# A change to a kernel

A Trainium2 kernel in raw Bass for eight cores. Each change is traced through the code before it is run; then its result is given, and at the end why.

## The inputs

From the reference program:

~~~python
kernel_name = 'mk_seq_preln_d1_jaxref_1024_5c959d'
def setup_inputs(seed: int = 0):
    np.random.seed(seed)
    _w = jnp.asarray
    def _L0_attn_setup():
        import jax, jax.numpy as jnp
        import numpy as np
        B, S, D = (4, 2048, 1024)
        key = jax.random.key(seed)
        k1, k2, k3, k4 = jax.random.split(key, 4)
        scale = 1.0 / np.sqrt(D)
        x = jax.random.normal(k1, (B, S, D), dtype=jnp.float32)
        Wq = jax.random.normal(k2, (D, D), dtype=jnp.float32) * scale
        Wk = jax.random.normal(k3, (D, D), dtype=jnp.float32) * scale
        Wv = jax.random.normal(k4, (D, D), dtype=jnp.float32) * scale
        return {'x': x, 'Wq': Wq, 'Wk': Wk, 'Wv': Wv}
    _L0_attn_in = _L0_attn_setup()
    def _L0_ffn_setup():
        import jax, jax.numpy as jnp
        import numpy as np
        E = 8
        K = 2
        D = 1024
        F = 1024
        B, S = (2, 2048)
        key = jax.random.key(seed)
        ks = jax.random.split(key, 8)
        sc = 1.0 / np.sqrt(D)
        scf = 1.0 / np.sqrt(F)
        return {'x': jax.random.normal(ks[0], (B, S, D), dtype=jnp.float32), 'gate_w': jax.random.normal(ks[1], (D, E), dtype=jnp.float32) * sc, 'sw_gate': jax.random.normal(ks[2], (D, F), dtype=jnp.float32) * sc, 'sw_up': jax.random.normal(ks[3], (D, F), dtype=jnp.float32) * sc, 'sw_down': jax.random.normal(ks[4], (F, D), dtype=jnp.float32) * scf, 'ew_gate': jax.random.normal(ks[5], (E, D, F), dtype=jnp.float32) * sc, 'ew_up': jax.random.normal(ks[6], (E, D, F), dtype=jnp.float32) * sc, 'ew_down': jax.random.normal(ks[7], (E, F, D), dtype=jnp.float32) * scf}
    _L0_ffn_in = _L0_ffn_setup()
    _d = {
        "L0_attn_x": _L0_attn_in["x"],
        "L0_attn_Wq": _L0_attn_in["Wq"],
        "L0_attn_Wk": _L0_attn_in["Wk"],
        "L0_attn_Wv": _L0_attn_in["Wv"],
        "L0_ffn_gate_w": _L0_ffn_in["gate_w"],
        "L0_ffn_sw_gate": _L0_ffn_in["sw_gate"],
        "L0_ffn_sw_up": _L0_ffn_in["sw_up"],
        "L0_ffn_sw_down": _L0_ffn_in["sw_down"],
        "L0_ffn_ew_gate": _L0_ffn_in["ew_gate"],
        "L0_ffn_ew_up": _L0_ffn_in["ew_up"],
        "L0_ffn_ew_down": _L0_ffn_in["ew_down"],
    }
    _x0 = _d["L0_attn_x"]
    _d["L0_attn_x"] = jax.random.normal(jax.random.fold_in(jax.random.key(seed), 1), (8, 4096, 1024), dtype=_x0.dtype)
    del _x0
    return _d
~~~

## The kernel

This version passes the check below. Parts that the changes do not touch are left out, as marked.

~~~python
import contextlib
import numpy as np
import ml_dtypes
import concourse.bass as bass
import concourse.mybir as mybir
from concourse.bass_utils import run_bass_kernel_spmd
F32 = mybir.dt.float32
BF16 = mybir.dt.bfloat16
I32 = mybir.dt.int32
AF = mybir.ActivationFunctionType
OP = mybir.AluOpType
AX = mybir.AxisListType
D = 1024
S = 4096
NBIN = 512
TC = 512
NCH = S // TC
NTT = TC // 128
NE = 8
NXR = 12
BATCHES = ((0, 1, 2, 3), (4, 5, 6), (7,))
NBT = 4 * NTT
NYR = 6
EPS = 1e-5
GR = 256
NGRAN = 2 * S // GR + NE - 1
NPAIR = 15
NSHORT = NGRAN - 2 * NPAIR
PAD = 512
PLACES = []
for _i in range(NPAIR):
    PLACES.append((2 * _i, 4))
    if _i in (1, 3, 4, 6, 8, 9, 11, 13, 14):
        PLACES.append((2 * NPAIR + sum(1 for _p in PLACES if _p[1] == 2), 2))
NPL = len(PLACES)
TILE0 = [sum(_p[1] for _p in PLACES[:_s]) for _s in range(NPL + 1)]
assert 2 * TC * BATCHES[-1][0] > NE * (2 * GR - 1)
MC_K512, MC_EOFF, MC_REV, MC_E8, MC_GI = 0, 8, 16, 24, 32
MC_GH, MC_GL, MC_P, MC_NH = MC_GI + NGRAN, MC_GI + 2 * NGRAN, MC_GI + 3 * NGRAN, MC_GI + 3 * NGRAN + 1
MC_ALL = MC_NH + 1
def _host_consts():
# ... lines 42 to 46 left out
    h = NBIN // 2
    ceven = np.concatenate([Cre[:, :h], Cim[:, :h]], axis=1)
    codd = np.concatenate([Cre[:, h:], Cim[:, h:]], axis=1)
    n = np.arange(D // 2)
    A = (2.0 / D) * np.cos(2 * np.pi * np.outer(perm, n) / D)
    A[0, :] = 1.0 / D
    B = -(2.0 / D) * np.sin(2 * np.pi * np.outer(perm, n) / D)
    B[0, :] = (1.0 / D) * np.cos(np.pi * n)
    def pack(arr, kt):
        f = arr.shape[1]
        return np.ascontiguousarray(
            arr.reshape(kt, 128, f).transpose(1, 0, 2).reshape(128, kt * f))
# ... lines 59 to 84 left out
        "pay0": pay.reshape(128, -1),
        "t1init": t1,
        "zrows": bfa(np.zeros((PAD, D))),
    }
def _events():
    ev = []
    for c in range(NCH):
        s, n = c - 1, c + 1
        a = lambda *pieces: ev.extend((k, c, i) for k, i in pieces)
        b = (lambda *pieces: ev.extend((k, n, i) for k, i in pieces)) if n < NCH else (lambda *pieces: None)
        f = (lambda *pieces: ev.extend((k, s, i) for k, i in pieces)) if c else (lambda *pieces: None)
        r = f if any(s == g[-1] for g in BATCHES) else (lambda *pieces: None)
        ev.append(("begin", c, 0))
        a(("specA", 0))
        f(("inv", 0), ("inv", 1))
        a(("specB", 0))
        f(("nm2", 0), ("inv", 2))
        a(("prod", 0), ("scan", 0), ("g", 0))
        f(("nm2", 1), ("inv", 3))
        a(("specA", 1))
        f(("nm2", 2))
        a(("specB", 1), ("prod", 1), ("specA", 2), ("scan", 1), ("g", 1), ("specB", 2))
        f(("nm2", 3), ("tp2", 0), ("tp2", 1))
        a(("prod", 2), ("specA", 3))
        f(("tp2", 2), ("tp2", 3))
        a(("scan", 2), ("g", 2), ("specB", 3))
        f(("gate", 0))
        a(("prod", 3))
        f(("hid", 0))
        r(("soft", 0))
        a(("scan", 3))
        f(("hid", 1))
        a(("g", 3))
        f(("hid", 2))
        r(("top2", 0))
        if n < NCH:
            b(("st1", 0))
            f(("hid", 3))
            r(("prefix", 0))
            b(("st1", 1), ("nm1", 0))
            f(("hid", 4))
            b(("st1", 2), ("nm1", 1))
            f(("hid", 5))
            r(("place", 0))
            b(("st1", 3), ("nm1", 2))
            f(("hid", 6), ("hid", 7))
            b(("nm1", 3))
            f(("down", 0))
            b(("tp1", 0))
            f(("down", 1))
            b(("tp1", 1))
            f(("down", 2))
            b(("tp1", 2))
            f(("down", 3))
            b(("tp1", 3))
            ev.extend(("scat", i, 0) for i in {4: (0,), 5: (1, 2), 6: (3,)}.get(c, ()))
        else:
            f(("hid", 3))
            a(("inv", 0), ("inv", 1))
            f(("hid", 4), ("prefix", 0))
            a(("nm2", 0))
            f(("hid", 5))
            a(("inv", 2))
            f(("place", 0), ("first", 0))
            a(("nm2", 1), ("inv", 3))
            f(("hid", 6))
            a(("nm2", 2))
            f(("hid", 7))
            a(("nm2", 3))
            f(("down", 0))
            a(("tp2", 0))
            f(("down", 1))
            a(("tp2", 1))
            f(("down", 2))
            a(("tp2", 2))
            f(("down", 3))
            a(("tp2", 3), ("gate", 0))
            ev.extend(("scat", i, 0) for i in (4, 5, 6))
            ev.append(("early", c, 0))
            a(("soft", 0), ("top2", 0), ("hid", 0), ("hid", 1), ("prefix", 0), ("hid", 2), ("place", 0),
              ("scat", 0), ("meta", 0), ("hid", 3), ("meta", 1), ("hid", 4), ("meta", 2), ("hid", 5),
              ("meta", 3), ("hid", 6), ("hid", 7), ("down", 0), ("down", 1), ("down", 2), ("down", 3))
    return ev
EVENTS = _events()
class Tick:
    def __init__(self, sem):
        self.sem = sem
        self.n = 0
    def up(self, instr):
        self.n += 1
        instr.then_inc(self.sem, 1)
        return self.n
def _build():
    nc = bass.Bass("TRN2", target_bir_lowering=False, dynamic_dma_scratch_size=8192)
    x_d = nc.dram_tensor("x", [S, D], F32, kind="ExternalInput")
    y_d = nc.dram_tensor("y", [S + PAD, D], F32, kind="ExternalOutput")
    w_dr = [nc.dram_tensor(nm, [128, 8 * D], F32, kind="ExternalInput")
            for nm in ("wq", "wk", "wv")]
    gw_d = nc.dram_tensor("gw", [D, 8], F32, kind="ExternalInput")
    sw_dr = [nc.dram_tensor(nm, [128, 8 * D], F32, kind="ExternalInput")
             for nm in ("swg", "swu", "swd")]
    ew_dr = [nc.dram_tensor(nm, [NE * 128, 8 * D], F32, kind="ExternalInput")
             for nm in ("ewg", "ewu", "ewd")]
    cst_d = {nm: nc.dram_tensor(nm, list(sh), dt, kind="ExternalInput")
# ... lines 189 to 194 left out
    eb_d = [nc.dram_tensor(nm, [NE * 128, 8 * D], BF16, kind="Internal")
            for nm in ("ebg", "ebu", "ebd")]
    xl_d = nc.dram_tensor("xl", [S + PAD, D], BF16, kind="Internal")
    t1_d = nc.dram_tensor("t1", [NE * S + PAD, 2], I32, kind="Internal")
    stack = contextlib.ExitStack()
    first = contextlib.ExitStack()
    second = contextlib.ExitStack()
    def sbuf(name, cols, dt=BF16, of=stack):
        return of.enter_context(nc.sbuf_tensor(name, [128, cols], dt))
    psum = lambda name, cols: stack.enter_context(nc.psum_tensor(name, [128, cols], F32))
    sem = lambda name: stack.enter_context(nc.semaphore(name))
    IDENT = sbuf("IDENT", 128)
    TRI = sbuf("TRI", 128)
    ONES = sbuf("ONES", 128)
    GW = sbuf("GW", 64)
    METAC = sbuf("METAC", MC_ALL, F32)
    ZERO = sbuf("ZERO", 8, F32)
    PAY = sbuf("PAY", 4 * S // 128, I32)
    IDX = sbuf("IDX", 2 * S // 128, I32)
    TAB0 = sbuf("TAB0", 2 * TILE0[1], I32)
    XLNTB = sbuf("XLNTB", 8 * TC)
    XLN = sbuf("XLN", NTT * D)
    HU = sbuf("HU", 8 * TC)
    SSB = sbuf("SSB", TC)
    STATS = sbuf("STATS", 2 * 12, F32)
    AGGR = sbuf("AGGR", 16, F32)
    VE = sbuf("VE", 8, F32)
    RSTD = sbuf("RSTD", 8, F32)
    SHIFT = sbuf("SHIFT", 8, F32)
    CARRY = sbuf("CARRY", 8, F32)
    RT = [sbuf(f"RT{i}", NBT, F32) for i in range(5)]
    LOG, SECOND, HOT1, HOT2, RANK = (sbuf(nm, NBT * 8, F32) for nm in ("LOG", "SECOND", "HOT1", "HOT2", "RANK"))
    MASK = sbuf("MASK", NBT * 8)
    BASE = sbuf("BASE", NBT * 8 + 8, F32)
    TAKEN = sbuf("TAKEN", 9, F32)
    F8 = sbuf("F8", 8, F32)
    F1 = sbuf("F1", 1, F32)
    FIDX = sbuf("FIDX", 2, I32)
    M_sb = [sbuf(f"M{i}", 8 * D, of=first) for i in range(3)]
    AINV = sbuf("AINV", 4 * NBIN, of=first)
    BINV = sbuf("BINV", 4 * NBIN, of=first)
    XLNTA = sbuf("XLNTA", 8 * TC, of=first)
    KRE = sbuf("KRE", 2 * TC, of=first)
    KIM = sbuf("KIM", 2 * TC, of=first)
    VRE = sbuf("VRE", TC, of=first)
    VIM = sbuf("VIM", TC, of=first)
    QRE = sbuf("QRE", 2 * TC, of=first)
    QIM = sbuf("QIM", 2 * TC, of=first)
    PROD = sbuf("PROD", 8 * TC, of=first)
    MEM = sbuf("MEM", 2 * TC, F32, of=first)
    TMPV = sbuf("TMPV", TC, of=first)
    TMPP = sbuf("TMPP", TC, of=first)
    SH = sbuf("SH", 3 * 8 * D, of=first)
    X = sbuf("X", NXR * D, F32, of=first)
    first.close()
    RING = [sbuf(f"RING{i}", 8 * D, of=second) for i in range(5)]
    MB = [sbuf(f"MB{i}", NGRAN * 8, F32, of=second) for i in range(2)]
    ML = [sbuf(f"ML{i}", NGRAN, F32, of=second) for i in range(8)]
    M8 = [sbuf(f"M8_{i}", 8, F32, of=second) for i in range(6)]
    M1 = [sbuf(f"M1_{i}", 1, F32, of=second) for i in range(2)]
    WIDX = sbuf("WIDX", NGRAN, I32, of=second)
    TI4 = sbuf("TI4", NGRAN, I32, of=second)
    TI2 = sbuf("TI2", NGRAN, I32, of=second)
    TAB = sbuf("TAB", 2 * TILE0[-1], I32, of=second)
    RING.append(sbuf("RING5", 8 * D, of=second))
    XT1 = sbuf("XT1", 8 * TC, of=second)
    YR = [sbuf(f"YR{i}", D, F32, of=second) for i in range(NYR)]
    second.close()
    XT = (XLNTB, XT1)
    PA = psum("PA", 1024)
    PB = psum("PB", 1024)
    PCD = psum("PCD", 1024)
    PE2 = psum("PE2", 512)
    PTR = psum("PTR", 512)
    CH = (PCD[:, 0:512], PCD[:, 512:1024], PE2[:, :])
    PAIR = (PA, PB)
    TP2 = (PA[:, 0:512], PA[:, 512:1024], PB[:, 0:512], PB[:, 512:1024])
    TPX = (PTR[:, :], PE2[:, :])
# ... lines 273 to 280 left out
    t1_out = sem("t1_out")
# ... lines 282 to 288 left out
    pe_tp1 = sem("pe_tp1")
# ... lines 290 to 297 left out
    act_spec = sem("act_spec")
    act_xt1 = sem("act_xt1")
# ... lines 300 to 302 left out
    act_xln1 = sem("act_xln1")
# ... lines 304 to 321 left out
    dve_step = sem("dve_step")
    pool_rs1 = sem("pool_rs1")
    pool_rs2 = sem("pool_rs2")
    pool_g = sem("pool_g")
    pool_step = sem("pool_step")
    def xt(c, tl):
        s = (4 * c + tl) % NXR
        return X[:, s * D:(s + 1) * D]
    def xslot(tt):
        return XLN[:, tt * D:(tt + 1) * D]
    STAGE = ([X[:, (4 + k) * D:(5 + k) * D] for k in range(8)],
             [SH[:, 2 * k * D:2 * (k + 1) * D].bitcast(F32) for k in range(8)],
             [M_sb[2][:, 2 * k * D:2 * (k + 1) * D].bitcast(F32) for k in range(4)]
             + [AINV[:, :].bitcast(F32), BINV[:, :].bitcast(F32)]
             + [XLNTA[:, 2 * k * D:2 * (k + 1) * D].bitcast(F32) for k in range(2)])
    PROJ_PARTS = ((2, 2), (2, 2), (3, 2))
    WPM = ((XLNTB[:, :], HU[:, :]), (SH[:, 16 * D:20 * D], SH[:, 20 * D:24 * D]),
           (X[:, 8 * D:10 * D].bitcast(BF16), X[:, 10 * D:12 * D].bitcast(BF16)))
    TP2L = (PCD[:, 0:512], PCD[:, 512:1024], PE2[:, :], PCD[:, 0:512])
    def batch_of(c):
        i = next(i for i, g in enumerate(BATCHES) if c in g)
        return i, NTT * len(BATCHES[i]), BATCHES[i][0]
    def g_sem(gm):
        cn, m = gm // 4, gm % 4
        return (dve_g3, cn + 1) if m == 3 else (pool_g, cn * 3 + m + 1)
    def n_of(s):
        return PLACES[s][1] * 128
    def tab(s):
        return TAB0[:, :] if s == 0 else TAB[:, 2 * TILE0[s]:2 * TILE0[s + 1]]
    def tensor_prog(pe):
        def chain(out, parts, signal=None, last_needs=None):
            for k, (l, r) in enumerate(parts):
                if last_needs is not None and k == len(parts) - 1:
                    pe.wait_ge(*last_needs)
                i = pe.matmul(out, l, r, start=(k == 0), stop=(k == len(parts) - 1))
            if signal is not None:
                i.then_inc(signal, 1)
        def transposes(bank, tile, signal):
            to = bank.bitcast(BF16)
            for k in range(8):
                i = pe.transpose(to[:, k * 128:(k + 1) * 128],
                                 xslot(tile)[:, k * 128:(k + 1) * 128], IDENT[:, :])
            i.then_inc(signal, 1)
        def spec(cn, m, j):
            q = m * 6 + j
            if q >= 3 or cn:
                pe.wait_ge(act_spec, cn * 24 + q - 2)
            if q == 0:
                pe.wait_ge(act_xt1, cn * 4 + 4)
            w, part = ((1, 0), (1, 1), (0, 0), (2, 0), (2, 1), (0, 1))[j]
            col = (m // 2) * 512 + part * 256 + (m % 2) * 128
            chain(CH[j % 3],
                  [(M_sb[w][:, k * D + col:k * D + col + 128], XLNTA[:, k * TC:(k + 1) * TC])
                   for k in range(8)], pe_spec)
        def inverse(cn, tt):
            if tt == 0 and cn == 0:
                pe.wait_ge(cst_in["a_inv"], 16)
                pe.wait_ge(cst_in["b_inv"], 16)
            if tt == 0:
                pe.wait_ge(act_spec, cn * 24 + 24)
                pe.wait_ge(pool_g, cn * 3 + 3)
                pe.wait_ge(dve_g3, cn + 1)
# ... lines 384 to 390 left out
            for par in range(2):
                chain(pair[:, par * 512:(par + 1) * 512],
# ... lines 393 to 395 left out
                      pe_inv if par else None)
        def hidden(n, fm, wg, wu, src, cols):
            pair = PAIR[fm % 2]
            if fm >= 2:
                pe.wait_ge(act_silu, n - 1)
            chain(pair[:, 0:cols],
                  [(wg[:, k * D + fm * 128:k * D + (fm + 1) * 128], src[:, k * TC:k * TC + cols])
                   for k in range(8)], pe_h)
            if fm >= 2:
                pe.wait_ge(dve_hu, n - 1)
            chain(pair[:, 512:512 + cols],
                  [(wu[:, k * D + fm * 128:k * D + (fm + 1) * 128], src[:, k * TC:k * TC + cols])
                   for k in range(8)], pe_u)
        def down(acc, wd, tl, hu_all):
            for dh in range(2):
                chain(acc[:, dh * 512:(dh + 1) * 512],
                      [(HU[:, k * TC + tl * 128:k * TC + (tl + 1) * 128],
                        wd[:, k * D + dh * 512:k * D + (dh + 1) * 512]) for k in range(8)],
                      pe_down if dh else None, hu_all if dh == 0 else None)
        def tp1(cn, t):
            if not cn and not t:
                pe.wait_ge(cst_in["ident"], 16)
            pe.wait_ge(act_xln1, cn * 4 + t + 1)
            if cn or t:
                pe.wait_ge(act_xt1, cn * 4 + t)
            if t == 0 and cn >= 2:
                pe.wait_ge(dve_logit, cn - 1)
                if cn - 2 == BATCHES[batch_of(cn - 2)[0]][-1]:
                    pe.wait_ge(dve_pos, batch_of(cn - 2)[0] + 1)
            transposes(PTR[:, :], t, pe_tp1)
        for w in range(3):
            for par in range(2):
                if w == 0:
                    pe.wait_ge(cst_in["codd" if par else "ceven"], 16)
                pe.wait_ge(dve_wsum, 8 * w + 4 * (par + 1))
                for dm in range(8):
# ... lines 432 to 434 left out
                    chain(CH[i % 3],
                          [(WPM[w][par][:, k * D + dm * 128:k * D + (dm + 1) * 128],
                            PROD[:, par * 4 * NBIN + k * NBIN:par * 4 * NBIN + (k + 1) * NBIN])
                           for k in range(4)], pe_m)
        for t in range(NTT):
            tp1(0, t)
        pe.wait_ge(cst_in["tri"], 16)
        pe.wait_ge(cst_in["ones"], 16)
        pe.wait_ge(gw_in, 16)
        pe.wait_ge(act_m, 48)
        for kind, c, a in EVENTS:
            if kind == "specA":
                for j in range(3):
                    spec(c, a, j)
            elif kind == "specB":
                for j in range(3, 6):
                    spec(c, a, j)
            elif kind == "inv":
                inverse(c, a)
            elif kind == "tp1":
                tp1(c, a)
            elif kind == "tp2":
                pe.wait_ge(act_xln2, c * 4 + a + 1)
# ... lines 458 to 486 left out
            elif kind == "down":
# ... lines 488 to 491 left out
                else:
                    pe.wait_ge(dve_hu, c * 8 + 7 + a)
                down(PAIR[a % 2], SH[:, 16 * D:24 * D], a, (dve_hu, c * 8 + 8) if a == 0 else None)
        def tpx(s, t):
            i = TILE0[s] + t
            pe.wait_ge(row_in[t], 16 * (sum(1 for p in PLACES[:s] if p[1] > t) + 1))
            if i >= 2:
                pe.wait_ge(act_xtx, i - 1)
            else:
                pe.wait_ge(dve_pos, len(BATCHES))
            transposes(TPX[i % 2], t, pe_tpx)
        for t in range(PLACES[0][1]):
            tpx(0, t)
        for s in range(NPL):
            nt = PLACES[s][1]
            cols = n_of(s)
            for fm in range(8):
                n = NCH * 8 + s * 8 + fm
                if fm < 2:
                    if s == 0:
                        pe.wait_ge(dve_add, NCH * 4 - 1 + fm)
                    elif fm == 1 or PLACES[s - 1][1] == 4:
                        pe.wait_ge(dve_y, TILE0[s - 1] + 2 if fm == 0 else TILE0[s])
                if fm == 0:
                    pe.wait_ge(act_xtx, TILE0[s + 1])
                    pe.wait_ge(ring_in[3 * s % 6], 16 * (s // 2 + 1))
                    pe.wait_ge(ring_in[(3 * s + 1) % 6], 16 * (s // 2 + 1))
                hidden(n, fm, RING[3 * s % 6], RING[(3 * s + 1) % 6], XT[s % 2], cols)
                if s + 1 < NPL and fm >= 8 - PLACES[s + 1][1]:
                    tpx(s + 1, fm - 8 + PLACES[s + 1][1])
            pe.wait_ge(ring_in[(3 * s + 2) % 6], 16 * (s // 2 + 1))
            hu = NCH * 8 + s * 8
            for tl in range(nt):
                last = tl == nt - 1
                acc = PB if last else (PA if tl == 1 else PCD)
                if tl == 0 and s:
                    pe.wait_ge(dve_y, TILE0[s] - 1)
                elif tl == 2:
                    pe.wait_ge(dve_y, TILE0[s] + 1)
                if tl == 0:
                    pe.wait_ge(dve_hu, hu + 7)
                down(acc, RING[(3 * s + 2) % 6], tl, (dve_hu, hu + 8) if tl == 0 else None)
    def scalar_prog(act):
        def xt_copy(dest, bank, t, signal):
            act.copy(out=dest[:, :].rearrange("p (k n) -> p k n", n=TC)[:, :, t * 128:(t + 1) * 128],
                     in_=bank.bitcast(BF16).rearrange("p (k n) -> p k n", n=128)).then_inc(signal, 1)
        def tp1(cn, t):
            act.wait_ge(pe_tp1, cn * 4 + t + 1)
            xt_copy(XLNTA, PTR[:, :], t, act_xt1)
        def norm(cn, t, j, signal):
            act.activation(xslot(t), xt(cn, t), AF.Identity, bias=SHIFT[:, j:j + 1],
                           scale=RSTD[:, j:j + 1]).then_inc(signal, 1)
        def nm1(cn, t):
            if cn >= 2:
                act.wait_ge(pe_tp2, (cn - 2) * 4 + t + 1)
                act.wait_ge(xl_out[t], 16 * (cn - 1))
            elif cn:
                act.wait_ge(pe_tp1, t + 1)
            act.wait_ge(pool_rs1, cn * 4 + t + 1)
            norm(cn, t, t, act_xln1)
        def nm2(cn, t):
            if cn + 1 < NCH:
                act.wait_ge(pe_tp1, (cn + 1) * 4 + t + 1)
            else:
                act.wait_ge(pe_tp2, (cn - 1) * 4 + t + 1)
                act.wait_ge(xl_out[t], 16 * cn)
            act.wait_ge(pool_rs2, cn * 4 + t + 1)
            norm(cn, t, 4 + t, act_xln2)
        def spec_copy(cn, m, j):
            gm = cn * 4 + m
            b = (gm % 2) * TC
            dst = (KRE[:, b:b + TC], KIM[:, b:b + TC], QRE[:, b:b + TC],
                   VRE[:, :], VIM[:, :], QIM[:, b:b + TC])[j]
            act.wait_ge(pe_spec, cn * 24 + m * 6 + j + 1)
            if j == 0 and gm >= 2:
                act.wait_ge(dve_prod, 2 * gm - 2)
            if j == 2 and gm >= 2:
                act.wait_ge(*g_sem(gm - 2))
            if j == 3 and gm >= 1:
                act.wait_ge(dve_prod, 2 * gm)
            act.copy(out=dst, in_=CH[j % 3]).then_inc(act_spec, 1)
        def silu(n, fm, cols):
            act.wait_ge(pe_h, n + 1)
            if n:
                act.wait_ge(dve_hu, n)
            act.activation(SSB[:, 0:cols], PAIR[fm % 2][:, 0:cols], AF.Silu).then_inc(act_silu, 1)
        for i in range(48):
            w, par, dm = i // 16, i // 8 % 2, i % 8
            if i == 32:
                act.wait_ge(dve_wsum, 24)
            if w == 2 and dm % 4 == 3:
                nm1(0, 2 * par + dm // 4)
            act.wait_ge(pe_m, i + 1)
            act.copy(out=M_sb[w][:, dm * D + par * 512:dm * D + (par + 1) * 512],
                     in_=CH[i % 3]).then_inc(act_m, 1)
        for t in range(NTT):
            tp1(0, t)
        for kind, c, a in EVENTS:
            if kind == "specA":
                for j in range(3):
                    spec_copy(c, a, j)
            elif kind == "specB":
                for j in range(3, 6):
                    spec_copy(c, a, j)
            elif kind == "tp1":
                tp1(c, a)
            elif kind == "nm1":
                nm1(c, a)
            elif kind == "nm2":
                nm2(c, a)
            elif kind == "tp2":
                act.wait_ge(pe_tp2, c * 4 + a + 1)
                if a == 0 and c:
                    act.wait_ge(pe_u, c * 8)
                xt_copy(XLNTB, (TP2 if c < NCH - 1 else TP2L)[a], a, act_xt2)
            elif kind == "soft":
                b, nt, _ = batch_of(c)
                act.wait_ge(dve_soft, b + 1)
                act.activation(LOG[:, 0:8 * nt], LOG[:, 0:8 * nt], AF.Exp).then_inc(act_exp, 1)
            elif kind == "hid":
                silu(c * 8 + a, a, TC)
        def tpx(s, t):
            i = TILE0[s] + t
            act.wait_ge(pe_tpx, i + 1)
            if t == 0:
                act.wait_ge(pe_u, NCH * 8 + max(s - 1, 0) * 8)
            if s == 1 and t == 0:
                act.wait_ge(pe_down, NCH * 4)
                for k in range(NXR):
                    act.wait_ge(y_out[k], 16 * ((NCH * NTT - 1 - k) // NXR + 1))
            xt_copy(XT[s % 2], TPX[i % 2], t, act_xtx)
        for t in range(PLACES[0][1]):
            tpx(0, t)
        for s in range(NPL):
            for fm in range(8):
                silu(NCH * 8 + s * 8 + fm, fm, n_of(s))
                if s + 1 < NPL and fm >= 8 - PLACES[s + 1][1]:
                    tpx(s + 1, fm - 8 + PLACES[s + 1][1])
    def spectra(eng, tick, tmp, out, p, q, op, row, done):
        tick.up(eng.tensor_tensor(out, p[0], p[1], OP.mult))
        eng.wait_ge(tick.sem, tick.up(eng.tensor_tensor(tmp, q[0], q[1], OP.mult)))
        if row is not None:
            eng.wait_ge(tick.sem, tick.up(eng.tensor_tensor(out, out, tmp, op)))
            i = eng.tensor_tensor(out[0:1, :], row[0][0:1, :], row[1][0:1, :], OP.mult)
        else:
            i = eng.tensor_tensor(out, out, tmp, op)
        if done is not None:
            i.then_inc(done, 1)
        else:
            eng.wait_ge(tick.sem, tick.up(i))
    def query(eng, tick, tmp, cn, m, done):
        b = ((cn * 4 + m) % 2) * TC
        qre, qim = QRE[:, b:b + TC], QIM[:, b:b + TC]
        mre, mim = MEM[:, 0:TC], MEM[:, TC:2 * TC]
        eng.wait_ge(dve_scan, cn * 4 + m + 1)
        eng.wait_ge(act_spec, cn * 24 + m * 6 + 6)
        spectra(eng, tick, tmp, PROD[:, m * TC:(m + 1) * TC], (mre, qre), (mim, qim), OP.add,
                None if m else (mre, qre), None)
        spectra(eng, tick, tmp, PROD[:, (4 + m) * TC:(5 + m) * TC], (mim, qre), (mre, qim),
                OP.subtract, None if m else (mim, qim), done)
    def vector_prog(v):
        tick = Tick(dve_step)
        def fence(instr):
            v.wait_ge(dve_step, tick.up(instr))
        def w_sums(w):
            for op, par in ((OP.add, 0), (OP.subtract, 1)):
                for k in range(4):
                    if par == 0 and k % 2 == 0:
                        v.wait_ge(proj_in[w][k // 2], PROJ_PARTS[w][k // 2] * 16)
                    v.tensor_tensor(WPM[w][par][:, k * D:(k + 1) * D], STAGE[w][k], STAGE[w][k + 4],
                                    op).then_inc(dve_wsum, 1)
        def stats(x, j, signal):
            o = j % 2 * 12
            tick.up(v.bn_stats(STATS[:, o:o + 6], x[:, 0:512]))
            fence(v.bn_stats(STATS[:, o + 6:o + 12], x[:, 512:1024]))
            fence(v.bn_aggr(AGGR[:, j * 2:(j + 1) * 2], STATS[:, o:o + 12]))
            v.tensor_scalar(VE[:, j:j + 1], AGGR[:, 2 * j + 1:2 * j + 2], EPS, None,
                            OP.add).then_inc(signal, 1)
        def st1(cn, t):
            s = (4 * cn + t) % NXR
            v.wait_ge(x_in[s], 16 * ((4 * cn + t) // NXR + 1))
            stats(xt(cn, t), t, dve_var1)
        def products(cn, m):
            gm = cn * 4 + m
            b = (gm % 2) * TC
            kre, kim = KRE[:, b:b + TC], KIM[:, b:b + TC]
            vre, vim = VRE[:, :], VIM[:, :]
            v.wait_ge(act_spec, cn * 24 + m * 6 + 5)
            if m == 0 and cn:
                v.wait_ge(pe_inv, cn * 4)
            spectra(v, tick, TMPV[:, :], PROD[:, m * TC:(m + 1) * TC], (kre, vre), (kim, vim),
                    OP.subtract, None if m else (kre, vre), dve_prod)
            v.wait_ge(dve_prod, 2 * gm + 1)
            spectra(v, tick, TMPV[:, :], PROD[:, (4 + m) * TC:(5 + m) * TC], (kre, vim), (kim, vre),
                    OP.add, None if m else (kim, vim), dve_prod)
        def scan(cn, m):
            gm = cn * 4 + m
            v.wait_ge(dve_prod, 2 * gm + 2)
            if gm:
                v.wait_ge(*g_sem(gm - 1))
            for im in range(2):
                s = m + 4 * im
# ... lines 694 to 703 left out
        def inv_add(cn, tt):
            x = xt(cn, tt)
            pair = PAIR[tt % 2]
            v.wait_ge(pe_inv, cn * 4 + tt + 1)
            x2 = x.rearrange("p (h n) -> p h n", h=2)
            fence(v.tensor_tensor(x2, x2, pair[:, 0:512].unsqueeze(1).to_broadcast([128, 2, 512]),
                                  OP.add))
            tick.up(v.tensor_tensor(x[:, 0:512], x[:, 0:512], pair[:, 512:1024], OP.add))
            v.tensor_tensor(x[:, 512:1024], x[:, 512:1024], pair[:, 512:1024],
                            OP.subtract).then_inc(dve_inv, 1)
            v.wait_ge(dve_inv, cn * 4 + tt + 1)
            stats(x, 4 + tt, dve_var2)
        def mc(col, n=8):
            return METAC[:, col:col + n]
        def over_tiles(ap, nt):
            return ap.unsqueeze(1).to_broadcast([128, nt, 8])
        def over_experts(ap, nt):
            return ap.unsqueeze(2).to_broadcast([128, nt, 8])
        def te(ap, nt):
            return ap[:, 0:8 * nt].rearrange("p (t e) -> p t e", e=8)
        def logits(c):
            v.wait_ge(pe_gate, c + 1)
            o = (c - batch_of(c)[2]) * 32
            v.tensor_copy(LOG[:, o:o + 32], PTR[:, 0:32]).then_inc(dve_logit, 1)
        def soft(c):
            b, nt, _ = batch_of(c)
            v.wait_ge(dve_logit, c + 1)
            fence(v.tensor_reduce(RT[0][:, 0:nt], te(LOG, nt), AX.X, OP.max))
            v.tensor_tensor(te(LOG, nt), te(LOG, nt), over_experts(RT[0][:, 0:nt], nt),
                            OP.subtract).then_inc(dve_soft, 1)
        def one_hot(vals, top, out, nt):
            rank = te(RANK, nt)
            fence(v.tensor_reduce(top, te(vals, nt), AX.X, OP.max))
            fence(v.tensor_tensor(rank, te(vals, nt), over_experts(top, nt), OP.is_ge))
            fence(v.tensor_tensor(rank, rank, over_tiles(mc(MC_REV), nt), OP.mult))
            fence(v.tensor_reduce(RT[1][:, 0:nt], rank, AX.X, OP.max))
            fence(v.tensor_tensor(te(out, nt), over_tiles(mc(MC_REV), nt),
                                  over_experts(RT[1][:, 0:nt], nt), OP.is_equal))
# ... lines 742 to 781 left out
        def first_place(c):
            o = 8 * NTT * len(BATCHES[batch_of(c)[0]])
            p = METAC[:, MC_P:MC_P + 1]
            fence(v.tensor_scalar(TAKEN[:, 0:8], BASE[:, o:o + 8], 2.0 * GR, None, OP.is_ge))
            fence(v.tensor_tensor_scan(F8[:, :], TAKEN[:, 0:8], ZERO[:, :], 0.0, OP.add, OP.add))
            fence(v.tensor_scalar(F8[:, :], F8[:, :], 1.0, None, OP.is_equal))
            fence(v.tensor_tensor(TAKEN[:, 0:8], TAKEN[:, 0:8], F8[:, :], OP.mult))
            fence(v.tensor_tensor(F8[:, :], TAKEN[:, 0:8], mc(MC_E8), OP.mult))
            fence(v.tensor_reduce(F1[:, :], F8[:, :], AX.X, OP.add))
            tick.up(v.tensor_scalar(FIDX[:, 0:1], F1[:, :], 128.0, p, OP.mult, OP.add))
            v.tensor_scalar(FIDX[:, 1:2], F1[:, :], S / 4.0, p, OP.mult, OP.add).then_inc(dve_first, 1)
        def meta(part):
# ... lines 794 to 796 left out
            EP, XP, EO, PO, RR, IP, IR, T = (ML[i][:, :] for i in range(8))
            def b88(ap, ax):
                return ap.unsqueeze(ax).to_broadcast([128, 8, 8])
            def big(i):
                return MB[i][:, :].rearrange("p (g e) -> p g e", e=8)
            def bg(ap):
                return ap.unsqueeze(2).to_broadcast([128, NGRAN, 8])
            def be(ap):
                return ap.unsqueeze(1).to_broadcast([128, NGRAN, 8])
            if part == 0:
# ... lines 807 to 838 left out
            if part == 3:
# ... lines 840 to 857 left out
                v.tensor_scalar(TI2[:, :], XP, 0.5, p, OP.mult, OP.add).then_inc(dve_meta, 1)
        def hidden(n, fm, cols):
            v.wait_ge(act_silu, n + 1)
            v.wait_ge(pe_u, n + 1)
            v.tensor_tensor(HU[:, fm * TC:fm * TC + cols], SSB[:, 0:cols],
                            PAIR[fm % 2][:, 512:512 + cols], OP.mult).then_inc(dve_hu, 1)
        tick.up(v.memset(ZERO[:, :], 0.0))
        tick.up(v.memset(TAKEN[:, :], 0.0))
# ... lines 866 to 903 left out
        for s in range(NPL):
# ... lines 905 to 907 left out
            for tl in range(nt):
# ... lines 909 to 911 left out
                if i == 0:
                    for k in range(NXR):
                        v.wait_ge(y_out[k], 16 * ((NCH * NTT - 1 - k) // NXR + 1))
                if tl == 0:
                    v.wait_ge(tab_in[s % 3], 16 * (s // 3 + 1))
# ... lines 917 to 920 left out
    def gpsimd_prog(pool):
        tick = Tick(pool_step)
        def rstd(j, var, n, signal):
            pool.wait_ge(var, n)
            pool.wait_ge(pool_step, tick.up(pool.tensor_tensor(
                RSTD[:, j:j + 1], VE[:, j:j + 1], METAC[:, MC_NH:MC_NH + 1], OP.pow)))
            pool.tensor_scalar(SHIFT[:, j:j + 1], AGGR[:, 2 * j:2 * j + 1], RSTD[:, j:j + 1], -1.0,
                               OP.mult, OP.mult).then_inc(signal, 1)
        def cast_expert(i):
            rows = slice((i // 3) * 128, (i // 3 + 1) * 128)
            pool.dma_start(out=eb_d[i % 3][rows, :], in_=ew_dr[i % 3][rows, :]
                           ).then_inc(eb_out[i % 3], 16)
        by4 = t1_d[:, :].rearrange("(r a) w -> r (a w)", a=4)
        by2 = t1_d[:, :].rearrange("(r a) w -> r (a w)", a=2)
        def table(s):
            g, nt = PLACES[s]
            if s >= 3:
                pool.wait_ge(tab_in[s % 3], 16 * (s // 3))
            pool.indirect_dma_start(
                out=tab(s), out_offset=None,
                in_=by4 if nt == 4 else by2,
                in_offset=bass.IndirectOffsetOnAxis(
                    ap=FIDX[:, 1:2] if s == 0 else (TI4 if nt == 4 else TI2)[:, g:g + 1], axis=0)
            ).then_inc(tab_in[s % 3], 16)
        def rows(s):
            pool.wait_ge(tab_in[s % 3], 16 * (s // 3 + 1))
            for t in range(PLACES[s][1]):
                if s:
                    pool.wait_ge(pe_tpx, TILE0[s])
                pool.indirect_dma_start(
                    out=xslot(t), out_offset=None, in_=xl_d[:, :],
                    in_offset=bass.IndirectOffsetOnAxis(
                        ap=tab(s)[:, 2 * t:2 * t + 1], axis=0)
                ).then_inc(row_in[t], 16)
        def matrix(s, kind):
            q = 3 * s + kind
            if q >= 6:
# ... lines 958 to 962 left out
                pool.wait_ge(ring_in[q % 6], 16 * (q // 6))
            g = PLACES[s][0]
            pool.indirect_dma_start(
                out=RING[q % 6][:, :], out_offset=None, in_=eb_d[kind][:, :],
                in_offset=bass.IndirectOffsetOnAxis(
                    ap=FIDX[:, 0:1] if s == 0 else WIDX[:, g:g + 1], axis=0)
            ).then_inc(ring_in[q % 6], 16)
        pool.dma_start(out=GW[:, :].rearrange("p (k e) -> p k e", e=8),
                       in_=gw_d[:, :].rearrange("(k p) e -> p k e", p=128)).then_inc(gw_in, 16)
        pool.wait_ge(cst_in["metac"], 16)
        for t in range(NTT):
            rstd(t, dve_var1, t + 1, pool_rs1)
        cast = 0
        for kind, c, a in EVENTS:
            if kind == "begin" and c == 0:
                pool.wait_ge(pe_m, 32)
                pool.wait_ge(dve_wsum, 16)
                for i in range(3):
                    pool.dma_start(out=SH[:, i * 8 * D:(i + 1) * 8 * D], in_=sw_dr[i][:, :]
                                   ).then_inc(sh_in[i], 16)
            elif kind == "st1":
                rstd(a, dve_var1, c * 4 + a + 1, pool_rs1)
            elif kind == "inv":
                rstd(4 + a, dve_var2, c * 4 + a + 1, pool_rs2)
            elif kind == "g" and a < 3:
                query(pool, tick, TMPP[:, :], c, a, pool_g)
                cast_expert(c * 3 + a)
            elif kind == "scat":
                pool.wait_ge(dve_pos, batch_of(c)[0] + 1)
                if c == 0:
                    pool.wait_ge(cst_in["t1init"], 16)
                for j in range(c * 8, c * 8 + 8):
                    pool.indirect_dma_start(
                        out=t1_d[:, :],
                        out_offset=bass.IndirectOffsetOnAxis(ap=IDX[:, j:j + 1], axis=0),
                        in_=PAY[:, 2 * j:2 * j + 2], in_offset=None).then_inc(t1_out, 16)
            elif kind == "early":
                pool.wait_ge(dve_first, 1)
                pool.wait_ge(t1_out, 16 * 8 * c)
                table(0)
                pool.wait_ge(pe_inv, NCH * 4)
                for i in range(3):
                    pool.wait_ge(eb_out[i], 16 * NE)
                matrix(0, 0)
                matrix(0, 1)
                pool.wait_ge(pe_tp2, NCH * 4)
                for t in range(NTT):
                    pool.wait_ge(xl_out[t], 16 * NCH)
                rows(0)
# ... lines 1012 to 1014 left out
        matrix(1, 1)
        pool.wait_ge(t1_out, 16 * 8 * NCH)
        table(1)
        table(2)
# ... lines 1019 to 1021 left out
        for k in range(NXR):
            pool.wait_ge(y_out[k], 16 * ((NCH * NTT - 1 - k) // NXR + 1))
        matrix(1, 2)
        for s in range(NPL):
            if s + 2 < NPL:
                rows(s + 2)
                matrix(s + 2, 0)
                matrix(s + 2, 1)
            for tl in range(PLACES[s][1]):
                i = TILE0[s] + tl
                if tl == 0 and s:
# ... lines 1033 to 1048 left out
    def sync_prog(sp):
        def load(nm, dst):
            sp.dma_start(out=dst, in_=cst_d[nm][:, :]).then_inc(cst_in[nm], 16)
        def x_load(c, tl):
            i = 4 * c + tl
            if i >= NXR:
                sp.wait_ge(y_out[i % NXR], 16 * (i // NXR))
            sp.dma_start(out=xt(c, tl), in_=x_d[c * TC + tl * 128:c * TC + (tl + 1) * 128, :]
                         ).then_inc(x_in[i % NXR], 16)
# ... lines 1058 to 1085 left out
        for tl in range(NTT):
            x_load(0, tl)
        sp.wait_ge(dve_wsum, 8)
        for tl in range(NTT):
            x_load(1, tl)
        for nm, dst in (("tri", TRI), ("ones", ONES), ("pay0", PAY)):
# ... lines 1092 to 1111 left out
        for k in range(NXR):
            sp.wait_ge(y_out[k], 16 * ((NCH * NTT - 1 - k) // NXR + 1))
    with nc.Block() as block:
        block.tensor(tensor_prog)
# ... lines 1116 to 1121 left out
_NC_CACHE = None
def kernel(L0_attn_x, L0_attn_Wq, L0_attn_Wk, L0_attn_Wv, L0_ffn_gate_w,
# ... lines 1124 to 1126 left out
    if _NC_CACHE is None:
        _NC_CACHE = _build()
# ... lines 1129 to 1131 left out
    def blocks(w):
        w = np.asarray(w, dtype=np.float32)
        n = w.shape[0] if w.ndim == 3 else 1
        return np.ascontiguousarray(
            w.reshape(n, 8, 128, D).transpose(0, 2, 1, 3).reshape(n * 128, 8 * D))
# ... lines 1137 to 1154 left out
~~~

## The check

Each version is built for the chip and then run in the instruction-level simulator with its race detector on. The run must end, and the outputs must be finite and agree with the reference within bounds. A version can fail by a data race, a semaphore race, a deadlock, NaN or inf, wrong values, a read of memory that it has not written, or a refusal by the build. The simulator fills memory that was never written with NaN and refuses most reads of bytes that still belong to an earlier tile. The race detector takes semaphore waits and drains, with what follows from them, as order. Queue order serves between TensorE's matmuls and transposes, except in the row-tile case below; on another engine it does not order a compute instruction's write after an earlier compute instruction's read, whatever the distance. It also counts as data races, when nothing orders them, two engines on one PSUM bank and 32-partition quadrant, reads included; two matmuls from different row tiles of one tiling mode into one bank and quadrant; and two Pool instructions in which different Q7 cores both read or both write the same 16 partitions, the cores being counted from each operand's start partition. A wait on an engine's compute instruction covers its earlier compute instructions. Most reads of SBUF or PSUM bytes last written under another tensor's name are refused, padding included.

## Change 1, to the kernel above

~~~diff
--- before.py
+++ after.py
@@ -18,8 +18,8 @@
 NTT = TC // 128
 NE = 8
 NXR = 12
-BATCHES = ((0, 1, 2, 3), (4, 5, 6), (7,))
-NBT = 4 * NTT
+BATCHES = ((0, 1, 2), (3, 4, 5), (6, 7))
+NBT = 3 * NTT
 NYR = 6
 EPS = 1e-5
 GR = 256
@@ -88,82 +88,121 @@
     }
 def _events():
     ev = []
+    waiting = []
     for c in range(NCH):
         s, n = c - 1, c + 1
         a = lambda *pieces: ev.extend((k, c, i) for k, i in pieces)
         b = (lambda *pieces: ev.extend((k, n, i) for k, i in pieces)) if n < NCH else (lambda *pieces: None)
         f = (lambda *pieces: ev.extend((k, s, i) for k, i in pieces)) if c else (lambda *pieces: None)
         r = f if any(s == g[-1] for g in BATCHES) else (lambda *pieces: None)
+        def scatter(count):
+            ev.extend(waiting[:count])
+            del waiting[:count]
+        per = 2 if n == NCH else 1
         ev.append(("begin", c, 0))
+        if c == 0:
+            a(("specA", 0))
+            b(("st1", 0), ("st1", 1), ("nm1", 0))
+            a(("specB", 0), ("prod", 0), ("scan", 0), ("g", 0))
+            b(("st1", 2), ("nm1", 1))
+            a(("specA", 1))
+            b(("st1", 3), ("nm1", 2))
+            a(("specB", 1), ("prod", 1))
+            b(("nm1", 3))
+            a(("specA", 2), ("scan", 1), ("g", 1), ("specB", 2), ("prod", 2), ("specA", 3), ("scan", 2),
+              ("g", 2), ("specB", 3))
+            b(("tp1", 0), ("tp1", 1), ("tp1", 2), ("tp1", 3))
+            a(("prod", 3), ("scan", 3), ("g", 3))
+            continue
         a(("specA", 0))
+        scatter(per)
         f(("inv", 0), ("inv", 1))
         a(("specB", 0))
         f(("nm2", 0), ("inv", 2))
-        a(("prod", 0), ("scan", 0), ("g", 0))
+        a(("prod", 0), ("scan", 0))
+        scatter(per)
+        a(("g", 0))
         f(("nm2", 1), ("inv", 3))
         a(("specA", 1))
         f(("nm2", 2))
-        a(("specB", 1), ("prod", 1), ("specA", 2), ("scan", 1), ("g", 1), ("specB", 2))
+        scatter(per)
+        a(("specB", 1), ("prod", 1), ("specA", 2), ("scan", 1), ("g", 1))
+        scatter(per)
+        a(("specB", 2))
         f(("nm2", 3), ("tp2", 0), ("tp2", 1))
         a(("prod", 2), ("specA", 3))
         f(("tp2", 2), ("tp2", 3))
-        a(("scan", 2), ("g", 2), ("specB", 3))
+        a(("scan", 2), ("g", 2))
+        scatter(per)
+        a(("specB", 3))
         f(("gate", 0))
         a(("prod", 3))
         f(("hid", 0))
-        r(("soft", 0))
+        if n < NCH:
+            r(("soft", 0))
         a(("scan", 3))
         f(("hid", 1))
         a(("g", 3))
+        scatter(per)
         f(("hid", 2))
-        r(("top2", 0))
         if n < NCH:
             b(("st1", 0))
             f(("hid", 3))
-            r(("prefix", 0))
             b(("st1", 1), ("nm1", 0))
+            scatter(per)
+            r(("top2", 0))
             f(("hid", 4))
             b(("st1", 2), ("nm1", 1))
+            scatter(per)
             f(("hid", 5))
-            r(("place", 0))
             b(("st1", 3), ("nm1", 2))
-            f(("hid", 6), ("hid", 7))
+            scatter(per)
+            f(("hid", 6))
+            r(("prefix", 0))
+            f(("hid", 7))
             b(("nm1", 3))
+            scatter(per)
             f(("down", 0))
             b(("tp1", 0))
+            r(("place", 0))
+            if s == BATCHES[-2][-1]:
+                f(("first", 0))
             f(("down", 1))
             b(("tp1", 1))
+            scatter(per)
             f(("down", 2))
             b(("tp1", 2))
+            scatter(per)
             f(("down", 3))
             b(("tp1", 3))
-            ev.extend(("scat", i, 0) for i in {4: (0,), 5: (1, 2), 6: (3,)}.get(c, ()))
+            if any(s == g[-1] for g in BATCHES):
+                waiting.extend(("scat", i, j) for g in BATCHES if g[-1] == s for i in g for j in range(8))
         else:
             f(("hid", 3))
             a(("inv", 0), ("inv", 1))
-            f(("hid", 4), ("prefix", 0))
+            f(("hid", 4))
             a(("nm2", 0))
+            scatter(per)
             f(("hid", 5))
-            a(("inv", 2))
-            f(("place", 0), ("first", 0))
-            a(("nm2", 1), ("inv", 3))
+            a(("inv", 2), ("nm2", 1), ("inv", 3))
             f(("hid", 6))
             a(("nm2", 2))
+            scatter(per)
             f(("hid", 7))
             a(("nm2", 3))
             f(("down", 0))
+            scatter(len(waiting))
             a(("tp2", 0))
             f(("down", 1))
             a(("tp2", 1))
             f(("down", 2))
             a(("tp2", 2))
             f(("down", 3))
-            a(("tp2", 3), ("gate", 0))
-            ev.extend(("scat", i, 0) for i in (4, 5, 6))
-            ev.append(("early", c, 0))
-            a(("soft", 0), ("top2", 0), ("hid", 0), ("hid", 1), ("prefix", 0), ("hid", 2), ("place", 0),
-              ("scat", 0), ("meta", 0), ("hid", 3), ("meta", 1), ("hid", 4), ("meta", 2), ("hid", 5),
-              ("meta", 3), ("hid", 6), ("hid", 7), ("down", 0), ("down", 1), ("down", 2), ("down", 3))
+            a(("tp2", 3), ("gate", 0), ("early", 0), ("soft", 0), ("hid", 0), ("hid", 1), ("top2", 0),
+              ("hid", 2), ("prefix", 0), ("hid", 3), ("place", 0))
+            ev.extend(("scat", i, j) for i in BATCHES[-1] for j in range(8))
+            a(("hid", 4), ("meta", 0), ("hid", 5), ("hid", 6), ("meta", 1), ("hid", 7), ("down", 0),
+              ("meta", 2), ("down", 1), ("down", 2), ("meta", 3), ("down", 3))
     return ev
 EVENTS = _events()
 class Tick:
@@ -337,6 +376,8 @@
     PROJ_PARTS = ((2, 2), (2, 2), (3, 2))
     WPM = ((XLNTB[:, :], HU[:, :]), (SH[:, 16 * D:20 * D], SH[:, 20 * D:24 * D]),
            (X[:, 8 * D:10 * D].bitcast(BF16), X[:, 10 * D:12 * D].bitcast(BF16)))
+    TP1 = (PCD[:, 0:512], PCD[:, 512:1024], PE2[:, :], PTR[:, :])
+    TP1F = (PA[:, 0:512], PA[:, 512:1024], PB[:, 0:512], PTR[:, :])
     TP2L = (PCD[:, 0:512], PCD[:, 512:1024], PE2[:, :], PCD[:, 0:512])
     def batch_of(c):
         i = next(i for i, g in enumerate(BATCHES) if c in g)
@@ -368,7 +409,7 @@
                 pe.wait_ge(act_spec, cn * 24 + q - 2)
             if q == 0:
                 pe.wait_ge(act_xt1, cn * 4 + 4)
-            w, part = ((1, 0), (1, 1), (0, 0), (2, 0), (2, 1), (0, 1))[j]
+            w, part = ((1, 0), (1, 1), (2, 0), (2, 1), (0, 0), (0, 1))[j]
             col = (m // 2) * 512 + part * 256 + (m % 2) * 128
             chain(CH[j % 3],
                   [(M_sb[w][:, k * D + col:k * D + col + 128], XLNTA[:, k * TC:(k + 1) * TC])
@@ -416,13 +457,15 @@
             if not cn and not t:
                 pe.wait_ge(cst_in["ident"], 16)
             pe.wait_ge(act_xln1, cn * 4 + t + 1)
-            if cn or t:
-                pe.wait_ge(act_xt1, cn * 4 + t)
-            if t == 0 and cn >= 2:
+            if cn and t == 0:
+                pe.wait_ge(act_spec, cn * 24)
+            if cn >= 1 and t == 3:
+                pe.wait_ge(act_xt1, cn * 4)
+            if cn >= 2 and t == 3:
                 pe.wait_ge(dve_logit, cn - 1)
                 if cn - 2 == BATCHES[batch_of(cn - 2)[0]][-1]:
                     pe.wait_ge(dve_pos, batch_of(cn - 2)[0] + 1)
-            transposes(PTR[:, :], t, pe_tp1)
+            transposes((TP1 if cn else TP1F)[t], t, pe_tp1)
         for w in range(3):
             for par in range(2):
                 if w == 0:
@@ -517,7 +560,7 @@
                     pe.wait_ge(ring_in[3 * s % 6], 16 * (s // 2 + 1))
                     pe.wait_ge(ring_in[(3 * s + 1) % 6], 16 * (s // 2 + 1))
                 hidden(n, fm, RING[3 * s % 6], RING[(3 * s + 1) % 6], XT[s % 2], cols)
-                if s + 1 < NPL and fm >= 8 - PLACES[s + 1][1]:
+                if 0 < s < NPL - 1 and fm >= 8 - PLACES[s + 1][1]:
                     tpx(s + 1, fm - 8 + PLACES[s + 1][1])
             pe.wait_ge(ring_in[(3 * s + 2) % 6], 16 * (s // 2 + 1))
             hu = NCH * 8 + s * 8
@@ -531,13 +574,15 @@
                 if tl == 0:
                     pe.wait_ge(dve_hu, hu + 7)
                 down(acc, RING[(3 * s + 2) % 6], tl, (dve_hu, hu + 8) if tl == 0 else None)
+                if s == 0:
+                    tpx(1, tl)
     def scalar_prog(act):
         def xt_copy(dest, bank, t, signal):
             act.copy(out=dest[:, :].rearrange("p (k n) -> p k n", n=TC)[:, :, t * 128:(t + 1) * 128],
                      in_=bank.bitcast(BF16).rearrange("p (k n) -> p k n", n=128)).then_inc(signal, 1)
         def tp1(cn, t):
             act.wait_ge(pe_tp1, cn * 4 + t + 1)
-            xt_copy(XLNTA, PTR[:, :], t, act_xt1)
+            xt_copy(XLNTA, (TP1 if cn else TP1F)[t], t, act_xt1)
         def norm(cn, t, j, signal):
             act.activation(xslot(t), xt(cn, t), AF.Identity, bias=SHIFT[:, j:j + 1],
                            scale=RSTD[:, j:j + 1]).then_inc(signal, 1)
@@ -560,14 +605,14 @@
         def spec_copy(cn, m, j):
             gm = cn * 4 + m
             b = (gm % 2) * TC
-            dst = (KRE[:, b:b + TC], KIM[:, b:b + TC], QRE[:, b:b + TC],
-                   VRE[:, :], VIM[:, :], QIM[:, b:b + TC])[j]
+            dst = (KRE[:, b:b + TC], KIM[:, b:b + TC], VRE[:, :], VIM[:, :],
+                   QRE[:, b:b + TC], QIM[:, b:b + TC])[j]
             act.wait_ge(pe_spec, cn * 24 + m * 6 + j + 1)
             if j == 0 and gm >= 2:
                 act.wait_ge(dve_prod, 2 * gm - 2)
-            if j == 2 and gm >= 2:
+            if j == 4 and gm >= 2:
                 act.wait_ge(*g_sem(gm - 2))
-            if j == 3 and gm >= 1:
+            if j == 2 and gm >= 1:
                 act.wait_ge(dve_prod, 2 * gm)
             act.copy(out=dst, in_=CH[j % 3]).then_inc(act_spec, 1)
         def silu(n, fm, cols):
@@ -625,8 +670,11 @@
         for s in range(NPL):
             for fm in range(8):
                 silu(NCH * 8 + s * 8 + fm, fm, n_of(s))
-                if s + 1 < NPL and fm >= 8 - PLACES[s + 1][1]:
+                if 0 < s < NPL - 1 and fm >= 8 - PLACES[s + 1][1]:
                     tpx(s + 1, fm - 8 + PLACES[s + 1][1])
+            if s == 0:
+                for t in range(NTT):
+                    tpx(1, t)
     def spectra(eng, tick, tmp, out, p, q, op, row, done):
         tick.up(eng.tensor_tensor(out, p[0], p[1], OP.mult))
         eng.wait_ge(tick.sem, tick.up(eng.tensor_tensor(tmp, q[0], q[1], OP.mult)))
@@ -676,7 +724,7 @@
             b = (gm % 2) * TC
             kre, kim = KRE[:, b:b + TC], KIM[:, b:b + TC]
             vre, vim = VRE[:, :], VIM[:, :]
-            v.wait_ge(act_spec, cn * 24 + m * 6 + 5)
+            v.wait_ge(act_spec, cn * 24 + m * 6 + 4)
             if m == 0 and cn:
                 v.wait_ge(pe_inv, cn * 4)
             spectra(v, tick, TMPV[:, :], PROD[:, m * TC:(m + 1) * TC], (kre, vre), (kim, vim),
@@ -991,14 +1039,13 @@
                 pool.wait_ge(dve_pos, batch_of(c)[0] + 1)
                 if c == 0:
                     pool.wait_ge(cst_in["t1init"], 16)
-                for j in range(c * 8, c * 8 + 8):
-                    pool.indirect_dma_start(
-                        out=t1_d[:, :],
-                        out_offset=bass.IndirectOffsetOnAxis(ap=IDX[:, j:j + 1], axis=0),
-                        in_=PAY[:, 2 * j:2 * j + 2], in_offset=None).then_inc(t1_out, 16)
+                j = c * 8 + a
+                pool.indirect_dma_start(
+                    out=t1_d[:, :], out_offset=bass.IndirectOffsetOnAxis(ap=IDX[:, j:j + 1], axis=0),
+                    in_=PAY[:, 2 * j:2 * j + 2], in_offset=None).then_inc(t1_out, 16)
             elif kind == "early":
                 pool.wait_ge(dve_first, 1)
-                pool.wait_ge(t1_out, 16 * 8 * c)
+                pool.wait_ge(t1_out, 16 * 8 * BATCHES[-1][0])
                 table(0)
                 pool.wait_ge(pe_inv, NCH * 4)
                 for i in range(3):
~~~

### Trace

1. Hunks in order.
 - `BATCHES` becomes (0,1,2),(3,4,5),(6,7), and `NBT` falls from 16 to 12. This touches LOG, HOT, RANK, MASK, BASE, RT and `dve_pos`.
 - `_events`: a `waiting` list spreads the scatters. Chunk 0 gets its own order with early `st1`/`nm1`. `soft` to `place`, `first`, `early` and `meta` move.
 - `TP1`, `TP1F`: `tp1` now uses PCD, PE2 and PTR, or PA, PB and PTR for chunk 0.
 - `spec`, `spec_copy` and `products`: j=2,3 are now VRE, VIM and j=4 is QRE. The product wait drops from +5 to +4.
 - `tp1` waits are rewritten.
 - `tpx(1, t)` moves behind the down matmuls of place 0, on PE and ACT.
 - The Pool scatter issues one index column per event, and `early` waits for 16*8*6.

2. Batches. The assert gives 2*512*6 = 6144 > 8*511 = 4088, so it holds. `first_place` runs with c=5, o = 8*4*3 = 96, and reads BASE[96:104]; BASE has 12*8+8 = 104 columns. It fits. `logits(7)` writes LOG at (7-6)*32 = 32..63 of 96, inside.

3. Scatter count. Chunk 3 appends 24 events. Chunk 4 calls `scatter(1)` twelve times and chunk 5 twelve times, so 24 are consumed. Chunk 6 appends 24. In chunk 7, six calls of two give 12, two more calls give 16, and `scatter(len(waiting))` takes the last 8. So 48 scatters precede `early`, and `t1_out` ≥ 16*8*6 = 768 is exactly all of them. The last 16 follow `early`, in which `rows(0)` has already waited for `tab_in[0]`, so the read by `table(0)` is finished. The total stays at 64*16.

4. Spectrum order. Does `j == 2` waiting on `dve_prod` 2*gm cycle with the products? For gm=1 it needs 2, and `prod 0` precedes `specA 1` in both event orders. For gm=2 it needs 4, and `prod 1` precedes `specA 2`. Chunk 1's `specA 0` needs 8, and `prod 3` is in chunk 0. The products need KRE, KIM, VRE and VIM, which are copies 1 to 4, so +4 is right. `query` still waits for +6 and QRE is guarded at j=4. No cycle.

5. `tp1` banks. For cn=1, t=0 waits for `act_spec` 24, so CH is empty; the later tiles use PCD's second half and PE2, covered by the same wait, since a wait covers earlier copies. PTR at t=3 waits for `act_xt1` 4 and, from cn=2, for `dve_logit`, plus `dve_pos` after a batch end. For cn=3 that is `dve_logit` 2; for cn=4, `dve_pos` 1, and DVE's `place` event precedes `tp1 3`. `spec` at q=0 waits for `act_xt1` cn*4+4 before reusing PCD. TP1F banks are first used again by `inverse(0, 0)`, behind `act_spec` 24. Closed.

6. PTR between `gate(6)` and `gate(7)`, now with no prefix between them. The DVE copy in `logits(6)` precedes its chunk 6 `hid` products, and PE waits for `dve_hu` before `gate(7)`. That wait covers the earlier copy.

7. `tpx(1, t)`. Place 1 is (2, 4), so four tiles match `NTT`. PE runs down 0, tpx 4, down 1, tpx 5, down 2 (waits for `dve_y` 1), tpx 6 (waits for `act_xtx` 5). ACT does its eight silus, then the four copies, so the order agrees. Banks PTR and PE2 are disjoint from PCD, PA and PB. Pool's `rows(2)` waits for `pe_tpx` 8, reached after down 3; the six YR buffers let DVE finish four tiles without Pool. No cycle on the printed lines.

8. The chunk 0 order. `nm1(1, 0)` needs `pool_rs1` 5, from DVE `st1(1, 0)`, from `x_in[4]`. Pool is past `pe_m` 32 by then, so no deadlock appears. The question is reuse: `stats(xt(1, 0), 0, ...)` rewrites AGGR[:, 0:2] and VE[:, 0:1], and Pool's `rstd` then rewrites RSTD[:, 0:1] and SHIFT[:, 0:1]. Who has finished reading chunk 0's values?

9. Old order: chunk 1's `st1` came after DVE had run `prod 0..3`, which wait for `act_spec`. The ACT copies behind that follow `nm1(0, t)`, which waits for `pool_rs1`. So both Pool's reads of VE and AGGR and ACT's reads of RSTD and SHIFT were covered.

10. New order: `a(("specA", 0))` then `b(("st1", 0), ("st1", 1), ("nm1", 0))`, with `prod 0` only later. DVE has no printed work at `specA`, so `st1(1, 0)` and `st1(1, 1)` run with only `v.wait_ge(x_in[s], ...)`. The load of slot 4 is issued after `sp.wait_ge(dve_wsum, 8)`, which says nothing of Pool or ACT. `w_sums` waits only for `proj_in`.

11. Pool side: `rstd(0, dve_var1, 5, pool_rs1)` writes RSTD[:, 0:1]. Its earlier printed waits are `pe_m` 32, `dve_wsum` 16 and `dve_var1`. ACT's reader `nm1(0, 0)` sits in the 48-copy loop at i = 35 (w=2, dm=3), `nm1(0, 1)` at i = 39. PE signals `pe_m` 32 at chain 31, before either, so it does not cover them. `dve_var1` 5 covers DVE's instructions, and DVE has no printed wait on ACT there. The same holds for j=1. Tiles 2 and 3 come after `prod 0`, whose `act_spec` 4 wait closes them.

12. Likewise DVE's `bn_aggr` into AGGR[:, 0:2] and `tensor_scalar` into VE[:, 0:1] are unordered after Pool's chunk 0 reads of those columns. Engines run in parallel and synchronise only through semaphores, as the Trainium skill's architecture overview says. A hidden wait in the DVE prologue or event loop (lines 866 to 903) could close this; the diff adds none there, and the old order did not need one.

13. Weighing. The batch, scatter, bank and place-0 moves close. The open place is the early `st1(1, 0)`/`st1(1, 1)`: statistics columns 0 and 1 are rewritten by DVE and Pool with no printed order after chunk 0's Pool and ACT readers. A data race is the expected first failure, most clearly RSTD and SHIFT between Pool and ACT; an unseen DVE wait is what would let the version pass.

Verdict before the run: it fails with a data race (chance of passing: 35 in 100).

### Result

The version failed with a data race.

~~~text
RaceCondition: Single-core race (core 0)
WRITE(AGGR) without proper synchronization with prior op READ(AGGR) which is Pool instruction #7, but this WRITE is only synchronized with Pool instructions through #4.
Prior Instruction I-15226 :  PL TensorScalarPtr out=[dt.float32@SHIFT_set:[[8, 128], [1, 1]]] in=[dt.float32@AGGR_set:[[16, 128], [1, 1]], dt.float32@RSTD_set:[[8, 128], [1, 1]], -1] op0=AluOpType.mult reverse0=False op1=AluOpType.mult reverse1=False apply_transpose=False is_tensor_scalar_addr=False is_scalar_tensor_tensor=False is_tensor_tensor_scan=False negate_second_output=False  update:S[pool_rs1]++1
Current Instruction I-10603 : DVE BNStatsAggregate out=[dt.float32@AGGR_set:[[16, 128], [1, 2]]] in=[dt.float32@STATS_set:[[24, 128], [1, 12]]]  update:S[dve_step]++1
~~~

## Trying a fix

Step 12 found it: DVE's `BNStatsAggregate` write to AGGR is `st1` of chunk 1, and Pool #7, the SHIFT-writing `TensorScalarPtr`, is `rstd`'s read for chunk 0. DVE is synchronised through #4 only. Waiting on `act_xln1` also closes steps 10 and 11.

~~~diff
--- before.py
+++ after.py
@@ -719,4 +719,6 @@
             s = (4 * cn + t) % NXR
             v.wait_ge(x_in[s], 16 * ((4 * cn + t) // NXR + 1))
+            if cn:
+                v.wait_ge(act_xln1, (cn - 1) * 4 + t + 1)
             stats(xt(cn, t), t, dve_var1)
         def products(cn, m):
~~~

The previous chunk's `nm1` waits for `pool_rs1` before it signals `act_xln1`, so both Pool's and ACT's readers precede DVE's rewrite, and `dve_var1` passes that order to Pool's next RSTD and SHIFT writes. ACT reaches `nm1(0, t)` without chunk 1 statistics; the wait could deadlock only if the left-out DVE prologue ran `w_sums(2)` later, which is unlikely. A second race hidden in the moved events is the larger risk. Chance of passing: 76 in 100.

The patched version passed the check.

The pass confirms that ordering DVE's rewrite after chunk 0's `nm1` removes the reported race; the patched version was not run on a chip. The patch cures it. It gives up the overlap of `st1(1, 0)` and `st1(1, 1)` each with chunk 0's `nm1` of the same tile; for later chunks the printed waits already gave this order. Moving those two `st1` pieces behind `("prod", 0)`, together with the `("nm1", 0)` that follows them, should also mend it, but was not run. The `st1` pieces alone would deadlock: ACT would wait in `nm1(1, 0)` for statistics that DVE makes only after `prod 0`, and `prod 0` waits for `act_spec` 4, whose copy stands behind that `nm1` on ACT. The deadlock forecast rested on left-out lines.

## Why change 1 failed

The rule, from the Trainium skill's architecture overview, is that engines run in parallel and are ordered only through semaphores. Before the change, `st1` followed the `prod` events, whose `act_spec` wait stood behind `nm1(0, t)` and so behind `pool_rs1`. A chip is exposed too: a late Pool read would take the next chunk's mean.

The trace in hindsight. Step 12 decided it; step 9 supplied the lost chain, and step 10 the new order that skips it.

Step 5 is false in "TP1F banks are first used again by `inverse(0, 0)`": TP1F also holds PTR, which `tp1(1, 3)` reuses first, behind `act_xt1` 4. Step 11 is false in "Its earlier printed waits are `pe_m` 32, `dve_wsum` 16 and `dve_var1`": `cst_in["metac"]` 16 and `pool_step` are printed too, and neither orders ACT's reads. Step 10's "with only `v.wait_ge(x_in[s], ...)`" likewise leaves out the `dve_step` fences in `stats`, which order DVE with itself alone. Step 13 expected RSTD and SHIFT "most clearly"; AGGR was reported.

The result settles step 12's doubt for AGGR: no unseen DVE wait covered that read. The RSTD and SHIFT pair was not reported, but the patched version orders it. Step 6 and the YR argument in step 7 rested on left-out lines.

To carry over. When a schedule moves a producer of small per-tile statistics ahead of other work, list which engines read the old values and find the wait in the skipped work that covered each of them.
